# A change to a kernel

A Trainium2 kernel in Tile. Each change is traced through the code before it is run; then its result is given, and at the end why.

## The inputs

From the reference program:

~~~python
kernel_name = 'mk_gnn_preln_d1_gnn_r8_0cdbfd'
_drawn_inputs = setup_inputs
def setup_inputs(seed: int=0):
    np.random.seed(seed)
    _w = jnp.asarray
    def _rec_inputs():
        import jax
        import jax.numpy as jnp
        _gk = jax.random.key(seed)
        x = -0.0008691 + 1 * jax.random.normal(jax.random.fold_in(_gk, 1), (6250, 128), jnp.float32)
        _s = jax.random.randint(jax.random.fold_in(_gk, 2), (100000,), 0, 6250, jnp.int32)
        _d = jax.random.randint(jax.random.fold_in(_gk, 3), (100000,), 0, 6250, jnp.int32)
        _loop = jnp.arange(6250, dtype=jnp.int32)
        src = jnp.concatenate([_s, _d, _loop])
        dst = jnp.concatenate([_d, _s, _loop])
        _o = jnp.argsort(dst, stable=True)
        src = src[_o]
        dst = dst[_o]
        return (x, src, dst)
    x, src, dst = _rec_inputs()
    def _L0_gnn_setup():
        import jax, jax.numpy as jnp
        import numpy as np
        N_NODES = 1250
        N_EDGES = 80000
        IN_CH = 128
        OUT_CH = 128
        key = jax.random.key(seed)
        k1, k2, k3, k4 = jax.random.split(key, 4)
        x = jax.random.normal(k1, (N_NODES, IN_CH), dtype=jnp.float32)
        edge_index = jax.random.randint(k2, (2, N_EDGES), 0, N_NODES, dtype=jnp.int64)
        bound = 1.0 / np.sqrt(2 * IN_CH)
        W = jax.random.uniform(k3, (OUT_CH, 2 * IN_CH), dtype=jnp.float32, minval=-bound, maxval=bound)
        b = jax.random.uniform(k4, (OUT_CH,), dtype=jnp.float32, minval=-bound, maxval=bound)
        return {'x': x, 'W': W, 'b': b, 'edge_index': edge_index}
    _L0_gnn_all = _L0_gnn_setup()
    _L0_gnn_in = {k: v for k, v in _L0_gnn_all.items() if k in ('W', 'b')}
    del _L0_gnn_all
    return {'x': x, 'src': src, 'dst': dst, 'L0_gnn_W': _L0_gnn_in['W'], 'L0_gnn_b': _L0_gnn_in['b']}
def setup_inputs(seed=0):
    import zlib
    import numpy as np
    out = dict(_drawn_inputs(seed))
    spreads = {}
    factors = {}
    for name, (base, spread) in spreads.items():
        noise = np.random.default_rng([zlib.crc32(name.encode()), seed]).standard_normal(out[name].shape)
        drawn = base * np.exp(spread * noise) if base else spread * noise
        out[name] = jnp.asarray(drawn.astype(out[name].dtype))
    for name, factor in factors.items():
        out[name] = (out[name] * factor).astype(out[name].dtype)
    return out
~~~

## The kernel

This version passes the check below. Parts that the changes do not touch are left out, as marked.

~~~python
import math
from contextlib import ExitStack
import concourse.bass as bass
import concourse.tile as tile
from concourse import mybir
from concourse.masks import make_identity
F32 = mybir.dt.float32
F32R = mybir.dt.float32r
BF16 = mybir.dt.bfloat16
F16 = mybir.dt.float16
I32 = mybir.dt.int32
I16 = mybir.dt.int16
AF = mybir.ActivationFunctionType
ALU = mybir.AluOpType
PSUM = bass.MemoryType.PSUM
DRAM = bass.MemoryType.DRAM
P = 128
FMAX = float.fromhex("0x1.fffffep+127")
FMAXR = float.fromhex("0x1.ffep+127")
VMAX = 1.0e30
WMAX = 1.0e30
EPS = 1e-5
MAGIC = 12582912.0
L = 125
LD = 49
WIN = 1792
NBLK = WIN // P
REST = 512
PT = 411
NS = 432
POS = 44
U = 8
GB = 5
TL = 10
PL = TL // 2
SLOTS = 4
MID = 62
ONE = 50
SQ = 64
WN = 14
def divisor_near(n, target, most):
    return min((d for d in range(1, most + 1) if n % d == 0), key=lambda d: abs(d - target))
def gnn_kernel(tc, x, src, dst, W, b, out):
    nc = tc.nc
    N, C = x.shape
    E = src.shape[0]
    Q = N // L
    assert C == P and Q * L == N and Q <= ONE and P * LD >= N and E >= WIN
    SB = divisor_near(E, max(math.isqrt(E), 1 + E // 400), 2048)
    NB = E // SB
    assert NB <= 512
    NG = NS // U
    assert NS % U == 0
    GQ = 10
    LASTD = N - (P - 1) * LD
    PARTS = ((0, 112), (112, L))
    deg = E / N
    near = [min(max(round((P * i + P / 2) / deg - WN / 2), 0), LD - WN) for i in range(NBLK)]
    XD = LD - 3 * P * NBLK * 2 // (4 * C)
    V = nc.vector
    G_ = nc.gpsimd
    A_ = nc.scalar
    T_ = nc.tensor
    def at(ap, offset, pattern):
        return bass.AP(tensor=ap.tensor, offset=ap.offset + offset, ap=pattern)
    def gather(o, table, idx):
        G_.indirect_dma_start(out=o, out_offset=None, in_=table,
                              in_offset=bass.IndirectOffsetOnAxis(ap=idx, axis=0))
    with ExitStack() as ctx:
        const = ctx.enter_context(tc.tile_pool(name="const", bufs=1))
        dram = ctx.enter_context(tc.tile_pool(name="dram", bufs=1, space=DRAM))
        Bt = dram.tile([N + 1, C], F32, name="Bt")
        XA = dram.tile([N, C], F32, name="XA")
        ZC = 257
        NZ = -(-(PT * (P - 1) + NS) // (P * ZC))
        ODD = NZ * P * ZC
        assert ODD >= P * REST
        Lt = dram.tile([2 * ODD, 1], F32, name="Lt")
        Sz = dram.tile([2 * Q - 1, P], F16, name="Sz")
        Sm = dram.tile([2 * Q - 1, P], F16, name="Sm")
        So = dram.tile([2, P], F16, name="So")
        M = dram.tile([P * (NS + 1), C], F32, name="M")
        M_v = M.rearrange("(k p) c -> p k c", p=P)
        bad = const.tile([1, 1], I32, name="bad")
        ident = const.tile([P, P], F32, name="ident")
        wT = const.tile([P, 2 * C], F32, name="wT")
        bb = const.tile([L, C], F32, name="bb")
        eps = const.tile([L, 1], F32, name="eps")
        with ExitStack() as body:
            body.enter_context(tc.manual_schedule())
            keep = body.enter_context(tc.tile_pool(name="keep", bufs=1))
            identb = keep.tile([P, P], BF16, name="identb")
            nid = keep.tile([P, P], F32R, name="nid")
            Bp = keep.tile([L + 1, 2, Q, C], F32R, name="Bp")
            Sel = keep.tile([P, Q, P], F16, name="Sel")
            acc = keep.tile([P, Q * (L + 1)], F32, name="acc")
            IQ = keep.tile([P, Q, NBLK], BF16, name="IQ")
            IW = keep.tile([P, WN, NBLK], BF16, name="IW")
            IL = keep.tile([P, LD, NBLK], BF16, name="IL")
            T3 = keep.tile([P, 3, P, NBLK], BF16, name="T3")
            TQ, TD, TV = (T3[:, i] for i in range(3))
            Vb = [keep.tile([P, 512], F16, name=f"Vb{i}") for i in range(2)]
            Vsq = keep.tile([P, 512], F32, name="Vsq")
            zero = keep.tile([P, 2 * ZC], BF16, name="zero")
            rows = keep.tile([P, GB, U, C], F32, name="rows")
# ... lines 106 to 110 left out
            HX = keep.tile([P, Q * C], F32, name="HX")
            hx16 = HX.bitcast(BF16)
            lists = keep.tile([P, WIN // 2 + REST], F32, name="lists")
            ridx, slim = lists[:, :NS].bitcast(I32), lists[:, NS:2 * NS]
            sdl = lists[:, WIN // 2:]
            badc = keep.tile([P, 24], F32, name="badc")
            ones = keep.tile([P, P], F32, name="ones")
            nbias = keep.tile([P, LD + 1], F32, name="nbias")
            ends = keep.tile([P, LD + 1], F32, name="ends")
            has = keep.tile([P, LD], F32, name="has")
            part = keep.tile([P, LD], F32, name="part")
            S0 = keep.tile([P, 1], F32, name="S0")
            last_e = keep.tile([P, LD], I32, name="last_e")
            lane = keep.tile([P, 1], F32, name="lane")
            shift_c = keep.tile([P, 3], F32, name="shift_c")
# ... lines 126 to 129 left out
            SLOT = (P + 2 * WN) * NBLK
            NLP = P // 2
            def build(u):
                o = (u % SLOTS) * SLOT
                OHQ = hx16[:, o:o + P * NBLK].rearrange("p (q b) -> p q b", b=NBLK)
                o += P * NBLK
                w = WN
                if u == NLP - 1:
                    o, w = SLOTS * SLOT, LD
                OHD = hx16[:, o:o + 2 * w * NBLK].rearrange("p (l w b) -> p l w b", w=w, b=NBLK)
                hots[u] = [OHQ, OHD]
                iw = IW if w == WN else IL
                def over(T, n):
                    return T[:, 2 * u:2 * u + 2].rearrange("p l (o b) -> p l o b", o=1).to_broadcast([P, 2, n, NBLK])
                def cmp_q(a, z):
                    iq = IQ[:, a:z].rearrange("p (o q) b -> p o q b", o=1).to_broadcast([P, 2, z - a, NBLK])
                    oh = at(OHQ, a * NBLK, [list(OHQ.ap[0]), [SQ * NBLK, 2], [NBLK, z - a], [1, NBLK]])
                    V.tensor_tensor(oh, over(TQ, z - a), iq, ALU.is_equal)
                def cmp_d():
                    i = iw.rearrange("p (o w) b -> p o w b", o=1).to_broadcast([P, 2, w, NBLK])
                    V.tensor_tensor(OHD, over(TD, w), i, ALU.is_equal)
                def mul_d():
                    V.tensor_tensor(OHD, OHD, over(TV, w), ALU.mult)
                return [cmp_d, mul_d, lambda: cmp_q(0, 25), lambda: cmp_q(25, Q)]
            def mats(u, b0, b1, ps_v):
                t, lp = divmod(u, PL)
                n = cols[t]
                if lp == 0 and b0 == 0:
                    pvs[t] = ps_v[0].tile([P, 512], F32, name=ps_v[1])
                    T_.matmul(pvs[t][:, :n], zero[:, :P], zero[:, :n], start=True, stop=True)
                OHQ, OHD = hots[u]
# ... lines 161 to 166 left out
            def values(t, a, z):
                z = min(z, cols[t] // (2 * LD))
                pv, v, f = (m[:, :cols[t]].rearrange("q (p l d) -> q l p d", l=2, d=LD) for m in (pvs[t], Vb[t % 2], Vsq))
                for l in range(2):
                    r = slice(SQ * l, SQ * l + Q)
                    A_.activation(f[SQ:SQ + Q, l, a:z], pv[r, l, a:z], AF.Square, bias=shift_c[r, 1:2])
                    A_.activation(v[:Q, l, a:z], pv[r, l, a:z], AF.Identity, bias=shift_c[r, 0:1])
                w = slice(a * 2 * LD, z * 2 * LD)
                A_.activation(Vb[t % 2][SQ:SQ + Q, w], Vsq[SQ:SQ + Q, w], AF.Identity, bias=shift_c[SQ:SQ + Q, 2:3])
            Gt = [None] * NG
            state = {"gathered": 0, "ran": 0, "prev": None}
            def gather_group():
                i = state["gathered"]
                state["gathered"] = i + 1
                G = rows[:, i % GB]
                Gt[i] = G
                for j in range(U):
                    k = i * U + j
                    gather(G[:, j], Bt[:, :], ridx[:, k:k + 1])
            def stream_step():
# ... lines 187 to 191 left out
                G = Gt[i]
# ... lines 193 to 198 left out
            def more_rows(to):
                while True:
                    if state["gathered"] < NG and state["ran"] > (state["gathered"] - GB) * U + U:
                        gather_group()
                        continue
                    if state["ran"] < min(to, NS, state["gathered"] * U):
                        stream_step()
                        continue
                    break
            with ExitStack() as pre:
                pool = pre.enter_context(tc.tile_pool(name="pre", bufs=1))
                ps_d = pre.enter_context(tc.tile_pool(name="ps_d", bufs=1, space=PSUM))
                ps_t = pre.enter_context(tc.tile_pool(name="ps_t", bufs=2, space=PSUM))
                ps_m = pre.enter_context(tc.tile_pool(name="ps_m", bufs=2, space=PSUM))
                dup_ = ps_d.tile([P, 4, 512], F32, name="dup").rearrange("p b n -> p (b n)")
                dup, spare = dup_[:, :WIN], dup_[:, WIN:]
                lasts_i = pool.tile([1, NB], I32, name="lasts_i")
                with nc.allow_non_contiguous_dma(reason="one element of each block"):
                    A_.dma_start(lasts_i, at(dst, SB - 1, [[E, 1], [SB, NB]]))
                w_sb = pool.tile([P, 2 * C], F32, name="w_sb")
                nc.sync.dma_start(w_sb, W)
                nc.sync.dma_start(bb, at(b, 0, [[0, L], [1, C]]))
                bsrc = pool.tile([33, C], F32, name="bsrc")
# ... lines 222 to 227 left out
                def load_x(q0):
                    for p0, p1 in PARTS:
                        nc.sync.dma_start(xs[p0:p1, q0:q0 + GQ], x_l[p0:p1, q0:q0 + GQ])
                def after(e, a, q0):
                    e.tensor_copy(xs[:1, q0, :1], a[:1, :1])
                    if a.shape[0] == P:
                        e.tensor_copy(xs[96:L, q0, :1], a[96:L, :1])
                    load_x(q0)
# ... lines 236 to 241 left out
                thr = pool.tile([P, 1], F32, name="thr")
                KA = pool.tile([P, 64 + WIN], I16, name="KA")
                KB = pool.tile([P, 64 + WIN], I16, name="KB")
                negr = pool.tile([1, C], F32, name="negr")
                odd_i = pool.tile([P, 1], I32, name="odd_i")
                odd = pool.tile([P, 1], F32, name="odd")
                tri = pool.tile([P, P], F32, name="tri")
                rows_ = pool.tile([1, 4, P], F16, name="rows")
                crow = pool.tile([1, 2, P], F32, name="crow")
                shifts = pool.tile([P, 3], F32, name="shifts")
                onesb = pool.tile([P, 1], BF16, name="onesb")
# ... lines 253 to 266 left out
                G_.iota(lane, pattern=[[1, 1]], base=0, channel_multiplier=1, allow_small_or_imprecise_dtypes=True)
                for i, v in enumerate((float(L - MID), L - MID + 0.5, -0.25)):
                    G_.memset(shift_c[:, i:i + 1], v)
                G_.memset(onesb, 1.0)
                G_.iota(IQ, pattern=[[1, Q], [0, NBLK]], base=0, channel_multiplier=0, allow_small_or_imprecise_dtypes=True)
                G_.iota(IL, pattern=[[1, LD], [0, NBLK]], base=1, channel_multiplier=0, allow_small_or_imprecise_dtypes=True)
                V.memset(badc, 0.0)
                V.memset(KA[:, :64], -1.0)
                V.memset(KB[:, :64], -1.0)
                V.tensor_copy(identb, ident)
                nidb = pool.tile([P, P], BF16, name="nidb")
                V.tensor_scalar_mul(nid, ident, -1.0)
                V.tensor_scalar_mul(nidb, ident, -1024.0)
                V.tensor_scalar(odd_i, odd_i, 1, None, op0=ALU.bitwise_and)
                V.tensor_scalar(odd, odd_i, float(ODD), None, op0=ALU.mult)
                lasts_f = eqs[1][:1].bitcast(F32)[:, :NB]
                A_.copy(lasts_f, lasts_i)
                p = ps_m.tile([P, 512], F32, name="pm")
                T_.matmul(p[:, :NB], ones[:1, :], lasts_f, start=True, stop=True)
                junk = eqs[0]
                below = pool.tile([P, 1], F32, name="below")
                below_i = pool.tile([P, 1], I32, name="below_i")
                within = pool.tile([P, 1], F32, name="within")
                begin = pool.tile([P, 1], F32, name="begin")
                begin_i = pool.tile([P, 1], I32, name="begin_i")
                V.tensor_scalar(junk[:, :NB], p[:, :NB], thr, None, op0=ALU.is_lt, op1=ALU.add, accum_out=below)
                V.tensor_scalar_min(below, below, float(NB - 1))
                V.tensor_copy(below_i, below)
                blk = swin[:, :SB]
                gather(blk, dst.rearrange("(b s) -> b s", s=SB), below_i[:, 0:1])
                big = pool.tile([P, WIN], F32, name="big")
                blk_f = big[:, :SB]
                stats = pool.tile([L, Q, 6], F32, name="stats")
                mv = pool.tile([L, Q, 2], F32, name="mv")
                rstd = pool.tile([L, Q], F32, name="rstd")
                nmr = pool.tile([L, Q], F32, name="nmr")
                def moments(q0, q1):
                    for q in range(q0, q1):
                        V.bn_stats(stats[:, q], xs[:, q])
                    for q in range(q0, q1):
                        V.bn_aggr(mv[:, q], stats[:, q])
                def roots(q0, q1):
                    A_.activation(rstd[:, q0:q1], mv[:, q0:q1, 1], AF.Sqrt, bias=eps)
                def scales(q0, q1):
                    r = rstd[:, q0:q1]
                    V.reciprocal(r, r)
                    V.scalar_tensor_tensor(nmr[:, q0:q1], mv[:, q0:q1, 0], -1.0, r, op0=ALU.mult, op1=ALU.mult)
                w12 = pool.tile([P, C], F32, name="w12")
                bsel = pool.tile([P, L], F32R, name="bsel")
                brow = pool.tile([P, 2, C], F32R, name="brow")
                whi = pool.tile([P, 2 * C], F32R, name="whi")
                wlo = pool.tile([P, 2 * C], F32R, name="wlo")
                V.tensor_sub(w12, w_sb[:, :C], w_sb[:, C:])
                p = ps_m.tile([P, 512], F32, name="pm")
# ... lines 321 to 334 left out
                V.tensor_copy(blk_f, blk)
                V.tensor_scalar(junk[:, :SB], blk_f, thr, None, op0=ALU.is_lt, op1=ALU.add, accum_out=within)
                V.scalar_tensor_tensor(begin, below, float(SB), within, op0=ALU.mult, op1=ALU.add)
                V.tensor_scalar_min(begin, begin, float(E - WIN))
                V.tensor_copy(begin_i, begin)
                dwin = pool.tile([P, WIN], I32, name="dwin")
                gather(swin, src.rearrange("(e o) -> e o", o=1), begin_i[:, 0:1])
                gather(dwin, dst.rearrange("(e o) -> e o", o=1), begin_i[:, 0:1])
                scales(0, GQ)
                nthr = pool.tile([P, 1], F32, name="nthr")
# ... lines 345 to 351 left out
                for i in range(NBLK):
                    G_.iota(IW[:, :, i], pattern=[[1, WN]], base=near[i] + 1, channel_multiplier=0,
                            allow_small_or_imprecise_dtypes=True)
                G_.iota(nbias, pattern=[[-2, LD + 1]], base=-1, channel_multiplier=0,
                        allow_small_or_imprecise_dtypes=True)
                G_.memset(none, -FMAX)
                G_.affine_select(out=tri, in_=ones, compare_op=ALU.is_gt, fill=0.0, base=0, pattern=[[1, P]],
                                 channel_multiplier=-1)
                G_.iota(kk, pattern=[[1, REST]], base=1, channel_multiplier=0, allow_small_or_imprecise_dtypes=True)
                for q0 in range(GQ, Q, GQ):
                    after(G_, dwin, q0)
                zf = zero.bitcast(F32)
                for o in (0, ODD):
# ... lines 365 to 382 left out
                NP_ = Q // 2
                steps = [dict() for _ in range(NP_)]
                lhl = [pool.tile([P, 2, 2 * C], F32R, name=f"lhl{i}") for i in range(2)]
                def bo_of(k):
                    g, i = divmod(2 * k, GQ)
                    a = bos[:L, (g % 2) * GQ * C:(g % 2 + 1) * GQ * C].rearrange("l (q c) -> l q c", c=C)
                    return a, a[:, i:i + 2], i
                def slot(i, k):
                    a = (lw, *lhl)[i][:, k % 2]
                    return a.rearrange("l (j c) -> l j c", c=C)
                def ln_scale(k):
                    for j in range(2):
                        q = 2 * k + j
                        A_.activation(slot(0, k)[:L, j], xs[:, q], AF.Relu, scale=rstd[:, q:q + 1], bias=nmr[:, q:q + 1])
                def ln_turn(k):
                    st = steps[k]
                    st["pt"] = ps_t.tile([P, 2, P], F32, name="pt")
                    for j in range(2):
                        T_.matmul(st["pt"][:, j, :L + 1], slot(0, k)[:L + 1, j], ident[:L + 1, :L + 1], start=j == 0,
                                  stop=True, is_transpose=True, skip_group_check=True)
                    A_.copy(slot(1, k)[:, :, :L + 1], st["pt"][:, :, :L + 1])
                def ln_low(k):
                    st = steps[k]
                    T_.matmul(st["pt"][:, :, :L + 1], nid, slot(1, k)[:, :, :L + 1], start=False, stop=True,
                              skip_group_check=True)
                    A_.copy(slot(2, k)[:, :, :L + 1], st["pt"][:, :, :L + 1])
                def ln_mul(k):
                    st = steps[k]
                    st["pm"] = ps_m.tile([P, 2, 2 * C], F32, name="pm")
                    T_.matmul(st["pm"][:L, :, C:], bsel, brow, start=True, stop=True, skip_group_check=True)
                    for j in range(2):
                        hi, lo = (slot(i, k)[:, j, :L] for i in (1, 2))
                        for a, w in ((hi, whi), (hi, wlo), (lo, whi), (lo, wlo)):
                            T_.matmul(st["pm"][:L, j], a, w, start=False, stop=True, skip_group_check=True)
                    bo, b2, i = bo_of(k)
                    A_.copy(Bp[:L, 0, 2 * k:2 * k + 2], st["pm"][:L, :, :C])
                    A_.copy(b2, st["pm"][:L, :, :C])
                    A_.copy(xs[:, 2 * k:2 * k + 2], st["pm"][:L, :, C:])
                    if i + 2 == GQ:
                        q0 = 2 * k + 2 - GQ
                        for p0, p1 in PARTS:
                            nc.sync.dma_start(Bt_l[p0:p1, q0:q0 + GQ], bo[p0:p1])
                            G_.dma_start(XA_l[p0:p1, q0:q0 + GQ], xs[p0:p1, q0:q0 + GQ], accum_op=ALU.add)
                def ln_rest(k):
                    st = steps[k]
                    T_.matmul(st["pm"][:L, :, :C], nid[:L, :L], Bp[:L, 0, 2 * k:2 * k + 2], start=False, stop=True,
                              skip_group_check=True)
                    A_.copy(Bp[:L, 1, 2 * k:2 * k + 2], st["pm"][:L, :, :C])
                ln_steps = NP_ + 4
                state["ln"] = 0
                def ln_to(n):
                    while state["ln"] < min(n, ln_steps):
                        k = state["ln"]
                        state["ln"] = k + 1
                        for f, d in ((ln_rest, 4), (ln_mul, 3), (ln_low, 2), (ln_turn, 1), (ln_scale, 0)):
                            if 0 <= k - d < NP_:
                                f(k - d)
                dlc = pool.tile([P, WIN], BF16, name="dlc")
                selfm = KB[:, :WIN].bitcast(BF16)
                v16 = lists[:, :WIN // 2].bitcast(BF16)
                q16 = pool.tile([P, WIN], BF16, name="q16")
                out_ = TV.rearrange("p s b -> p (s b)")
                V.tensor_scalar(big, swin, (1 - Q) * 0.5, 1.0 / Q, op0=ALU.add, op1=ALU.mult)
                V.tensor_scalar(v16, big, MAGIC, -MAGIC, op0=ALU.add, op1=ALU.add)
                V.scalar_tensor_tensor(q16, v16, float(-Q), swin, op0=ALU.mult, op1=ALU.add)
                V.tensor_scalar(dlc, dwin, nthr, 0.5, op0=ALU.add, op1=ALU.max)
                V.tensor_scalar_min(dlc, dlc, LD + 0.5)
                V.scalar_tensor_tensor(KA[:, 64:], dlc, 128.0, q16, op0=ALU.mult, op1=ALU.add)
                V.tensor_copy(KB[:, 64:], KA[:, 63:63 + WIN])
                ln_to(4)
                A_.activation(out_, dlc, AF.Square, bias=shifts[:, 0:1])
                A_.activation(out_, out_, AF.Relu, bias=shifts[:, 1:2])
                sl16 = sh_.bitcast(BF16)[:, :WIN]
                A_.activation(sl16, swin, AF.Identity, bias=nthr)
                srci = big.bitcast(I32)
                A_.activation(srci, swin, AF.Identity, bias=1.0)
                worth = v16
                A_.activation(worth, v16, AF.Identity, bias=shifts[:, 2:3])
                def turned(s_, t):
                    for b0 in range(0, NBLK, 8):
                        g = min(8, NBLK - b0)
                        pt = ps_t.tile([P, 8, P], BF16, name="ptb", tag="pt")
                        for j in range(g):
                            T_.transpose(pt[:, j], s_[:, (b0 + j) * P:(b0 + j + 1) * P], identb)
                        A_.copy(t[:, :, b0:b0 + g], pt[:, :g].rearrange("p b l -> p l b"))
                def count(m, e, first=False, last=False):
                    for c0 in range(0, WIN, 512):
                        c1 = min(c0 + 512, WIN)
                        T_.matmul(dup[:, c0:c1], m, e[:, c0:c1], start=first, stop=last)
                for s in range(1, POS + 1):
                    e = eqs[s % 3]
                    if s in (12, 24):
                        turned(*((q16, TQ) if s == 12 else (dlc, TD)))
                    if s == POS:
                        V.memset(e[:, :POS], 0.0)
                        V.tensor_tensor(e[:, POS:], dlc[:, POS:], dlc[:, :WIN - POS], ALU.is_equal)
                    else:
                        i1 = KB[:, 65 - s:65 - s + WIN] if s % 2 else KA[:, 64 - s:64 - s + WIN]
                        V.tensor_tensor(e, KA[:, 64:], i1, ALU.is_equal)
                    count(identb, e, first=s == 1)
                    for g, s0 in ((1, 1), (2, 9), (3, 17), (4, 25)):
                        if s == s0:
                            moments(g * GQ, (g + 1) * GQ)
                            roots(g * GQ, (g + 1) * GQ)
                        if s == s0 + 2:
                            scales(g * GQ, (g + 1) * GQ)
                    ln_to(4 + 14 * max(s - 3, 0) // (POS - 6))
                V.tensor_tensor(selfm, dlc, sl16, ALU.is_equal)
                count(nidb, out_)
                count(nidb, selfm, last=True)
                A_.mul(pk, dlc, 8192.0)
                G_.tensor_tensor(pk, pk, srci, ALU.add)
                ln_to(ln_steps - 4)
                res = KA[:, :WIN].bitcast(BF16)
                csum = big
                V.tensor_scalar(res, dup, 0.0, None, op0=ALU.is_gt)
                first = out_
                A_.activation(first, dup, AF.Square)
                A_.activation(first, first, AF.Relu, scale=-1.0, bias=1.0)
                move = dup.bitcast(I32)
                V.tensor_tensor_scan(csum, onesb.to_broadcast([P, WIN]), res, 0.0, op0=ALU.add, op1=ALU.subtract)
                V.scalar_tensor_tensor(sh_, csum, float(1 << 19), res, op0=ALU.mult, op1=ALU.mult)
                nres = pool.tile([P, 1], F32, name="nres")
                ncap = pool.tile([P, 1], F32, name="ncap")
                V.tensor_tensor(pk, pk, sh_, ALU.bitwise_or)
                V.tensor_scalar(nres, csum[:, WIN - 1:WIN], -1.0, float(WIN), op0=ALU.mult, op1=ALU.add)
                V.tensor_scalar_min(ncap, nres, float(REST))
                T_.matmul(spare[:, :1], tri, ncap, start=True, stop=True)
                ln_to(ln_steps)
                where_i = pool.tile([P, 1], I32, name="where_i")
                for i in range(11):
                    s = 1 << i
                    if s >= WIN:
                        break
                    parts = ((0, WIN - s),)
                    if s == 512:
                        parts = ((0, REST), (1024, min(1024 + REST, WIN - s)))
                    elif s == 1024:
                        parts = ((0, REST),)
                    for a, z in parts:
                        V.tensor_scalar(move[:, a:z], pk[:, a + s:z + s], 1 << (19 + i), None, op0=ALU.bitwise_and)
                        V.copy_predicated(pk[:, a:z], move[:, a:z], pk[:, a + s:z + s])
                    if i == 8:
                        V.tensor_scalar_add(S0, spare[:, :1], 0.0)
                        V.tensor_tensor(where_i, S0, odd, ALU.add)
                lv, lf = big[:, :REST], big[:, REST:2 * REST]
                li, ld = sh_[:, :REST], sh_[:, REST:2 * REST]
                V.tensor_scalar(ld, pk[:, :REST], 13, 63, op0=ALU.logical_shift_right, op1=ALU.bitwise_and)
                V.tensor_tensor(lf[:, 1:], ld[:, 1:], ld[:, :REST - 1], ALU.not_equal)
                V.memset(lf[:, :1], 1.0)
                V.tensor_scalar(li, pk[:, :REST], 8191, None, op0=ALU.bitwise_and)
                V.scalar_tensor_tensor(lf, lf, 0.5, li, op0=ALU.subtract, op1=ALU.mult)
                V.scalar_tensor_tensor(lv, kk, nres, lf, op0=ALU.is_le, op1=ALU.mult)
                G_.indirect_dma_start(out=Lt[:, :], out_offset=bass.IndirectOffsetOnAxis(ap=where_i[:, 0:1], axis=0),
                                      in_=lv, in_offset=None)
                pl = [big[:, 2 * REST:2 * REST + NS], KA.bitcast(F32)[:, :NS]]
                for a, o in zip(pl, (0, ODD)):
                    nc.sync.dma_start(a, at(Lt, o, [[PT, P], [1, NS]]))
                val = q16
                V.tensor_tensor(val, first, worth, ALU.mult)
                turned(val, TV)
                V.tensor_scalar(li.bitcast(F32), kk, nres, 63.0, op0=ALU.is_gt, op1=ALU.mult)
                V.tensor_tensor(sdl, ld, li.bitcast(F32), ALU.max)
                V.memset(acc[:, N:], 0.0)
                for v in Vb:
                    G_.memset(v[96:], 0.0)
                    G_.memset(v[32:64], 1.0)
                for i in range(SLOTS):
                    for o in (Q, SQ + Q):
                        V.memset(hx16[:, i * SLOT + o * NBLK:i * SLOT + (o + SQ - Q) * NBLK], 0.0)
                V.tensor_tensor(pl[0], pl[0], pl[1], ALU.add)
                V.tensor_scalar_mul(slim, pl[0], -2.0)
                V.scalar_tensor_tensor(ridx, slim, -1.0, slim, op0=ALU.mult, op1=ALU.max)
                V.tensor_scalar_mul(slim, slim, 1.0e34)
                for _ in range(GB):
# ... lines 558 to 564 left out
                    for f in build(u):
                        f()
                    mats(u, 0, NBLK, (ps_m, "pm"))
                values(0, 3, PL)
                for f in build(PL):
                    f()
                same, junk = KA[:, :WIN].bitcast(BF16), KB[:, :WIN].bitcast(BF16)
                V.tensor_tensor(same[:, 1:], dlc[:, 1:], dlc[:, :WIN - 1], ALU.not_equal)
                V.tensor_tensor(same[:, 1:], same[:, 1:], selfm[:, :WIN - 1], ALU.mult)
                V.tensor_scalar(same[:, :1], dlc[:, WIN - 1:], float(LD), None, op0=ALU.is_le)
                V.tensor_tensor(same[:, :1], same[:, :1], selfm[:, WIN - 1:], ALU.mult)
                A_.activation(same, same, AF.Copy, accum_out=badc[:, 8:9])
                V.scalar_tensor_tensor(junk[:, 1:], dwin[:, 1:], 1.0, dwin[:, :WIN - 1], op0=ALU.mult, op1=ALU.is_lt,
                                       accum_out=badc[:, 0:1])
                V.tensor_scalar(badc[:, 1:2], nres, float(REST), None, op0=ALU.is_gt)
                fin_ = KB.bitcast(F32)[:, :2 * C]
                def bounded(t, n_, m_, c):
                    for v, op, o in ((VMAX, ALU.is_lt, badc[:m_, c:c + 1]), (-VMAX, ALU.is_gt, badc[:m_, c + 1:c + 2])):
                        V.tensor_scalar(fin_[:m_, :n_], t, v, None, op0=op, op1=ALU.add, accum_out=o)
                        V.tensor_scalar(o, o, -1.0, float(n_), op0=ALU.mult, op1=ALU.add)
                nrow = pool.tile([1, P], F32, name="nrow")
                p = ps_m.tile([P, 512], F32, name="pm")
                T_.matmul(p[:1, :P], begin, ident, start=True, stop=True)
                T_.matmul(p[:1, P:2 * P], ncap, ident, start=True, stop=True)
                V.tensor_copy(nrow, p[:1, P:2 * P])
                V.tensor_tensor(nrow[:, :P - 1], nrow[:, :P - 1], nrow[:, 1:], ALU.add)
                V.tensor_scalar(nrow[:, :P - 1], nrow[:, :P - 1], float(REST), None, op0=ALU.is_lt, op1=ALU.add,
                                accum_out=badc[:1, 10:11])
                one_row = KB[:1].bitcast(F32)
                bs = one_row[:, 512:512 + 2 * P - 1]
                V.tensor_copy(bs[:, :P], p[:1, :P])
                V.tensor_tensor(bs[:, P:], bs[:, 1:P], bs[:, :P - 1], ALU.subtract)
                V.tensor_scalar(one_row[:, :P - 1], bs[:, P:], float(WIN), None, op0=ALU.is_ge, op1=ALU.add,
                                accum_out=badc[:1, 3:4])
                V.tensor_scalar(badc[:1, 4:5], bs[:, P - 1:P], float(E - WIN), None, op0=ALU.is_lt)
                V.tensor_scalar(badc[:1, 6:7], bs[:, 0:1], 0.0, None, op0=ALU.is_gt)
                fl = pool.tile([P, 2 * NBLK], F32, name="fl")
                dl_b = dlc.rearrange("p (b s) -> p b s", s=P)
                V.tensor_tensor(fl[:, :NBLK], dl_b[:, :, 0], IW[:, 0], ALU.is_lt)
                V.tensor_scalar_min(fl[:, NBLK:], dl_b[:, :, P - 1], float(LD))
                V.tensor_tensor(fl[:, NBLK:], fl[:, NBLK:], IW[:, WN - 1], ALU.is_gt)
                V.tensor_reduce(badc[:, 9:10], fl, axis=mybir.AxisListType.X, op=ALU.add)
                V.tensor_scalar(fl[:, :1], thr, float((P - 2) * LD), None, op0=ALU.is_lt)
                V.tensor_tensor(badc[:, 9:10], badc[:, 9:10], fl[:, :1], ALU.mult)
                V.tensor_scalar(fl[:, :1], thr, float((P - 1) * LD), None, op0=ALU.is_lt)
                V.tensor_scalar(fl[:, :1], fl[:, :1], float(LD - LASTD), float(LASTD), op0=ALU.mult, op1=ALU.add)
                V.tensor_tensor(badc[:, 8:9], badc[:, 8:9], fl[:, :1], ALU.not_equal)
                bounded(mv[:, :, 1], Q, L, 16)
                bounded(w_sb, 2 * C, P, 18)
                bounded(bb, C, L, 20)
            with ExitStack() as main:
                fin1 = main.enter_context(tc.tile_pool(name="fin1", bufs=1))
                mid = ExitStack()
                mid2 = mid.enter_context(ExitStack())
                ohp = mid2.enter_context(tc.tile_pool(name="ohp", bufs=5))
                two = mid2.enter_context(tc.tile_pool(name="two", bufs=2))
                ps_z = mid2.enter_context(tc.tile_pool(name="ps_z", bufs=3, space=PSUM))
                ps_s = mid2.enter_context(tc.tile_pool(name="ps_s", bufs=2, space=PSUM))
                ps_v = mid2.enter_context(tc.tile_pool(name="ps_v", bufs=1, space=PSUM))
                plan = {}
                def at_pair(t, i, f):
                    plan.setdefault((t, i), []).append(f)
# ... lines 627 to 637 left out
                        def piece(u=u, j=j):
                            if j == 0:
                                plan[u] = build(u)
                            plan[u][j]()
                        at_pair(t, 5 * r + j, piece)
                pairs = [(t, i) for t in range(len(tiles)) for i in range(0, Q, 2)]
                def one_hots(t, i):
                    n = cols[t]
                    both = []
                    for j in range(2):
                        z = ps_z.tile([P, 512], F32, name="z")
                        oh = ohp.tile([L + 1, TL * LD], F32R, name="oh")
                        T_.matmul(z[:, :n], Sel[:, Q - 1 - i - j], Vb[t % 2][:, :n], start=True, stop=True)
                        A_.activation(oh[:, :n], z[:L + 1, :n], AF.Relu)
                        both.append(oh)
                    return both
                def self_edges(q0):
                    pt = ps_z.tile([P, 512], F32, name="z")[:, :2 * (L + 1)].rearrange("c (j l) -> c j l", l=L + 1)
                    for j in range(2):
                        for e in range(2):
                            T_.matmul(pt[:, j], Bp[:L, e, q0 + j], nid[:L, :L + 1], start=e == 0, stop=e == 1)
                    A_.activation(acc[:, :N].rearrange("c (l q) -> c l q", q=Q)[:, :, q0:q0 + 2],
                                  pt[:, :, :L].rearrange("c j l -> c l j"), AF.Copy, scale=-1.0)
                oh = one_hots(*pairs[0])
                acc2 = None
                dump = fin1.tile([P, REST], BF16, name="dump")
                two_ = fin1.tile([P, LD], F32, name="two_")
# ... lines 665 to 669 left out
                xa0 = fin1.tile([P, XD, C], F32, name="xa")
                xa1 = t3f[:, :(LD - XD) * C].rearrange("p (d c) -> p d c", c=C)
                def xa_of(d0, d1):
                    return xa0[:, d0:d1] if d1 <= XD else xa1[:, d0 - XD:d1 - XD]
                def load_xa(d0, d1):
                    for e, d2, d3, p0, p1 in ((nc.sync, d0, min(d1, LASTD), 0, 112), (A_, d0, min(d1, LASTD), 112, P),
                                              (nc.sync, max(d0, LASTD), d1, 0, 112), (A_, max(d0, LASTD), d1, 112, P - 1)):
                        if d2 < d3:
                            e.dma_start(xa_of(d2, d3)[p0:p1],
                                        at(XA, (p0 * LD + d2) * C, [[LD * C, p1 - p0], [1, (d3 - d2) * C]]))
                def steps_until(k):
                    return min(NS, NS * max(k + 1 - wait, 0) // (until - wait))
                for k, (t, i) in enumerate(pairs):
                    n = cols[t]
                    c0 = tiles[t][0] * LD
                    if i == 0:
                        acc2 = two.tile([P, 2, TL * LD], F32, name="acc2")
                    for f in plan.get((t, i // 2), ()):
                        f()
                    nxt = one_hots(*pairs[k + 1]) if k + 1 < len(pairs) else None
                    ps = ps_s.tile([P, 2, 512], F32, name="ps")
                    for j in range(2):
# ... lines 692 to 699 left out
                    elif i == 0:
                        o = acc[:, c0:c0 + n].rearrange("c (o n) -> c o n", o=1).to_broadcast([P, 2, n])
                        V.tensor_tensor(a, ps[:, :, :n], o, ALU.max)
                    else:
                        V.tensor_tensor(a, a, ps[:, :, :n], ALU.max)
                    more_rows(steps_until(k))
                    oh = nxt
                    if k == Q // 2 - 1:
                        V.tensor_tensor(acc[:, c0:c0 + n], acc[:, c0:c0 + n], acc2[:, 0, :n], ALU.max)
                        V.tensor_tensor(acc[:, c0:c0 + n], acc[:, c0:c0 + n], acc2[:, 1, :n], ALU.max)
                    elif i == Q - 2:
                        V.tensor_tensor(acc[:, c0:c0 + n], acc2[:, 0, :n], acc2[:, 1, :n], ALU.max)
                    if i == 0 and t in (len(tiles) // 2, len(tiles) - 1):
                        load_xa(*((0, XD) if t < len(tiles) - 1 else (XD, LD)))
                    if t in (1, 2):
                        c = (t - 1) * (Q // 2) + i // 2
                        A_.activation(dump, sdl, AF.Sign, scale=2.0, bias=nbias[:, c:c + 1], accum_out=ends[:, c:c + 1])
                    if t == 3 and i == 0:
                        V.tensor_scalar(ends, ends, -0.5, 0.5 * REST, op0=ALU.mult, op1=ALU.add)
                        V.tensor_scalar(ends, ends, S0, None, op0=ALU.add)
                        s_, e_ = ends[:, :LD], ends[:, 1:]
                        V.tensor_tensor(has, e_, s_, ALU.is_gt)
                        V.tensor_scalar(part, s_, float(-(PT // 2)), 1.0 / PT, op0=ALU.add, op1=ALU.mult)
                        V.tensor_scalar(part, part, MAGIC, -MAGIC, op0=ALU.add, op1=ALU.add)
                        V.tensor_scalar(part, part, float(P - 1), None, op0=ALU.min)
                        V.scalar_tensor_tensor(e_, part, float(-PT), e_, op0=ALU.mult, op1=ALU.add)
                        V.tensor_tensor(e_, e_, has, ALU.mult)
                        V.tensor_scalar(two_, e_, float(NS), None, op0=ALU.is_gt, op1=ALU.add, accum_out=badc[:, 11:12])
                        V.tensor_scalar(e_, e_, float(NS), None, op0=ALU.min)
                        V.tensor_scalar(part, part, 0.0, lane, op0=ALU.max, op1=ALU.subtract)
                        V.tensor_tensor(part, part, has, ALU.mult)
                        V.tensor_scalar(part, part, lane, None, op0=ALU.add)
                        V.scalar_tensor_tensor(has, e_, float(P), part, op0=ALU.mult, op1=ALU.add)
                        V.tensor_copy(last_e, has)
                    if state["ran"] == NS and len(Rg) == 1:
# ... lines 735 to 741 left out
                fin = mid.enter_context(tc.tile_pool(name="fin", bufs=1))
                ps_f = mid.enter_context(tc.tile_pool(name="ps_f", bufs=4, space=PSUM))
                p = ps_f.tile([P, 4, P], F32, name="pf")
                T_.matmul(p[:1, 0, :24], ones[:, :1], badc, start=True, stop=True)
                bsum = fin.tile([1, 1], F32, name="bsum")
                V.tensor_reduce(bsum, p[:1, 0, :24], axis=mybir.AxisListType.X, op=ALU.add)
                V.tensor_copy(bad, bsum)
                acc_v = acc[:, :P * LD].rearrange("c (p d) -> c d p", d=LD)
                for R, (d0, d1) in zip(Rg, groups):
                    for j0 in range(d0, d1, 4):
                        j1 = min(j0 + 4, d1)
                        p = ps_f.tile([P, 4, P], F32, name="pf")
# ... lines 754 to 767 left out
        EB = divisor_near(E, P, P)
        beyond = nc.values_load(bad[0:1, 0:1], min_val=0, max_val=1 << 24)
        with tc.If(beyond > 0):
            with tc.tile_pool(name="any", bufs=1) as pool, tc.tile_pool(name="any2", bufs=2) as work, \
                    tc.tile_pool(name="ps_a", bufs=2, space=PSUM) as ps_a:
                BT = pool.tile([P, N], F32, name="BT")
                best = pool.tile([P, N], F32, name="best")
                V.memset(best, -FMAX)
                for n in range(Q):
                    t = work.tile([L, C], F32, name="t")
                    nc.sync.dma_start(t, Bt[1 + n * L:1 + (n + 1) * L, :])
                    p = ps_a.tile([P, P], F32, name="pa")
                    T_.transpose(p[:, :L], t, ident[:L, :L])
                    V.tensor_copy(BT[:, n * L:(n + 1) * L], p[:, :L])
                sd = pool.tile([1, 2, EB], I32, name="sd")
# ... lines 783 to 790 left out
                for n in range(Q):
                    R = work.tile([L, C], F32, name="R")
                    a = work.tile([L, C], F32, name="a")
                    xo = work.tile([L, C], F32, name="xo")
                    none = work.tile([L, C], F32, name="none")
                    mask = work.tile([L, C], I32, name="mask")
                    st = work.tile([L, 8], F32, name="st")
                    hT = work.tile([P, P], F32, name="hT")
# ... lines 799 to 804 left out
                    p = ps_a.tile([P, P], F32, name="pa")
                    T_.transpose(p[:, :L], a, ident[:L, :L])
                    A_.activation(hT[:, :L], p[:, :L], AF.Relu)
                    p = ps_a.tile([P, P], F32, name="pa")
                    T_.matmul(p[:L], hT[:, :L], wT[:, C:], start=True, stop=True)
                    V.tensor_tensor(a, p[:L], bb, ALU.add)
                    p = ps_a.tile([P, P], F32, name="pa")
# ... lines 812 to 818 left out
_INS = ["x", "src", "dst", "L0_gnn_W", "L0_gnn_b"]
def kernel(**inputs):
# ... lines 821 to 825 left out
    for name in _INS:
        a = np.ascontiguousarray(inputs[name])
        arrays[f"in_{name}"] = a
        args.append(nc.dram_tensor(f"in_{name}", a.shape, mybir.dt.from_np(a.dtype), kind="ExternalInput").ap())
    args.append(nc.dram_tensor("out_x", inputs["x"].shape, F32, kind="ExternalOutput").ap())
# ... lines 831 to 835 left out
~~~

## The check

Each version is built for the chip and then run in the instruction-level simulator with its race detector on. The run must end, and the outputs must be finite and agree with the reference within bounds. A version can fail by a data race, a semaphore race, a deadlock, NaN or inf, wrong values, a read of memory that it has not written, or a refusal by the build. The simulator fills memory that was never written with NaN and refuses most reads of bytes that still belong to an earlier tile. Tile gives a tile its slot at its first write; tiles of one tag take their slots in the order in which the code first writes them, while other ready work may be reordered; a deadlock over slots is found when the kernel is built. The race detector takes semaphore waits and drains, with what follows from them, as order. Queue order serves between TensorE's matmuls and transposes, except in the row-tile case below; on another engine it does not order a compute instruction's write after an earlier compute instruction's read, whatever the distance. It also counts as data races, when nothing orders them, two engines on one PSUM bank and 32-partition quadrant, reads included; two matmuls from different row tiles of one tiling mode into one bank and quadrant; and two Pool instructions in which different Q7 cores both read or both write the same 16 partitions, the cores being counted from each operand's start partition. A wait on an engine's compute instruction covers its earlier compute instructions. Most reads of SBUF or PSUM bytes last written under another tensor's name are refused, padding included.

## Change 1, to the kernel above

~~~diff
--- before.py
+++ after.py
@@ -438,10 +438,9 @@
                             if 0 <= k - d < NP_:
                                 f(k - d)
                 dlc = pool.tile([P, WIN], BF16, name="dlc")
-                selfm = KB[:, :WIN].bitcast(BF16)
                 v16 = lists[:, :WIN // 2].bitcast(BF16)
                 q16 = pool.tile([P, WIN], BF16, name="q16")
-                out_ = TV.rearrange("p s b -> p (s b)")
+                out_ = selfm = TV.rearrange("p s b -> p (s b)")
                 V.tensor_scalar(big, swin, (1 - Q) * 0.5, 1.0 / Q, op0=ALU.add, op1=ALU.mult)
                 V.tensor_scalar(v16, big, MAGIC, -MAGIC, op0=ALU.add, op1=ALU.add)
                 V.scalar_tensor_tensor(q16, v16, float(-Q), swin, op0=ALU.mult, op1=ALU.add)
@@ -454,8 +453,7 @@
                 A_.activation(out_, out_, AF.Relu, bias=shifts[:, 1:2])
                 sl16 = sh_.bitcast(BF16)[:, :WIN]
                 A_.activation(sl16, swin, AF.Identity, bias=nthr)
-                srci = big.bitcast(I32)
-                A_.activation(srci, swin, AF.Identity, bias=1.0)
+                A_.activation(big, swin, AF.Identity, bias=1.0)
                 worth = v16
                 A_.activation(worth, v16, AF.Identity, bias=shifts[:, 2:3])
                 def turned(s_, t):
@@ -471,35 +469,30 @@
                         T_.matmul(dup[:, c0:c1], m, e[:, c0:c1], start=first, stop=last)
                 for s in range(1, POS + 1):
                     e = eqs[s % 3]
-                    if s in (12, 24):
-                        turned(*((q16, TQ) if s == 12 else (dlc, TD)))
                     if s == POS:
                         V.memset(e[:, :POS], 0.0)
                         V.tensor_tensor(e[:, POS:], dlc[:, POS:], dlc[:, :WIN - POS], ALU.is_equal)
                     else:
                         i1 = KB[:, 65 - s:65 - s + WIN] if s % 2 else KA[:, 64 - s:64 - s + WIN]
                         V.tensor_tensor(e, KA[:, 64:], i1, ALU.is_equal)
-                    count(identb, e, first=s == 1)
+                    count(identb, e, first=s == 1, last=s == POS)
+                    if s == 6:
+                        count(nidb, out_)
+                    if s == 9:
+                        V.tensor_tensor(selfm, dlc, sl16, ALU.is_equal)
+                        count(nidb, selfm)
                     for g, s0 in ((1, 1), (2, 9), (3, 17), (4, 25)):
                         if s == s0:
                             moments(g * GQ, (g + 1) * GQ)
                             roots(g * GQ, (g + 1) * GQ)
                         if s == s0 + 2:
                             scales(g * GQ, (g + 1) * GQ)
-                    ln_to(4 + 14 * max(s - 3, 0) // (POS - 6))
-                V.tensor_tensor(selfm, dlc, sl16, ALU.is_equal)
-                count(nidb, out_)
-                count(nidb, selfm, last=True)
-                A_.mul(pk, dlc, 8192.0)
-                G_.tensor_tensor(pk, pk, srci, ALU.add)
+                    ln_to(4 + 6 * s // POS)
+                V.scalar_tensor_tensor(pk, dlc, 8192.0, big, op0=ALU.mult, op1=ALU.add)
                 ln_to(ln_steps - 4)
                 res = KA[:, :WIN].bitcast(BF16)
                 csum = big
                 V.tensor_scalar(res, dup, 0.0, None, op0=ALU.is_gt)
-                first = out_
-                A_.activation(first, dup, AF.Square)
-                A_.activation(first, first, AF.Relu, scale=-1.0, bias=1.0)
-                move = dup.bitcast(I32)
                 V.tensor_tensor_scan(csum, onesb.to_broadcast([P, WIN]), res, 0.0, op0=ALU.add, op1=ALU.subtract)
                 V.scalar_tensor_tensor(sh_, csum, float(1 << 19), res, op0=ALU.mult, op1=ALU.mult)
                 nres = pool.tile([P, 1], F32, name="nres")
@@ -520,8 +513,8 @@
                     elif s == 1024:
                         parts = ((0, REST),)
                     for a, z in parts:
-                        V.tensor_scalar(move[:, a:z], pk[:, a + s:z + s], 1 << (19 + i), None, op0=ALU.bitwise_and)
-                        V.copy_predicated(pk[:, a:z], move[:, a:z], pk[:, a + s:z + s])
+                        V.tensor_scalar(sh_[:, a:z], pk[:, a + s:z + s], 1 << (19 + i), None, op0=ALU.bitwise_and)
+                        V.copy_predicated(pk[:, a:z], sh_[:, a:z], pk[:, a + s:z + s])
                     if i == 8:
                         V.tensor_scalar_add(S0, spare[:, :1], 0.0)
                         V.tensor_tensor(where_i, S0, odd, ALU.add)
@@ -538,8 +531,14 @@
                 pl = [big[:, 2 * REST:2 * REST + NS], KA.bitcast(F32)[:, :NS]]
                 for a, o in zip(pl, (0, ODD)):
                     nc.sync.dma_start(a, at(Lt, o, [[PT, P], [1, NS]]))
+                same = junk = KB[:, :WIN].bitcast(BF16)
+                V.tensor_tensor(same[:, 1:], dlc[:, 1:], dlc[:, :WIN - 1], ALU.not_equal)
+                V.tensor_tensor(same[:, 1:], same[:, 1:], selfm[:, :WIN - 1], ALU.mult)
+                V.tensor_scalar(same[:, :1], dlc[:, WIN - 1:], float(LD), None, op0=ALU.is_le)
+                V.tensor_tensor(same[:, :1], same[:, :1], selfm[:, WIN - 1:], ALU.mult)
+                A_.activation(same, same, AF.Copy, accum_out=badc[:, 8:9])
                 val = q16
-                V.tensor_tensor(val, first, worth, ALU.mult)
+                V.scalar_tensor_tensor(val, dup, 0.0, worth, op0=ALU.is_equal, op1=ALU.mult)
                 turned(val, TV)
                 V.tensor_scalar(li.bitcast(F32), kk, nres, 63.0, op0=ALU.is_gt, op1=ALU.mult)
                 V.tensor_tensor(sdl, ld, li.bitcast(F32), ALU.max)
@@ -568,12 +567,6 @@
                 values(0, 3, PL)
                 for f in build(PL):
                     f()
-                same, junk = KA[:, :WIN].bitcast(BF16), KB[:, :WIN].bitcast(BF16)
-                V.tensor_tensor(same[:, 1:], dlc[:, 1:], dlc[:, :WIN - 1], ALU.not_equal)
-                V.tensor_tensor(same[:, 1:], same[:, 1:], selfm[:, :WIN - 1], ALU.mult)
-                V.tensor_scalar(same[:, :1], dlc[:, WIN - 1:], float(LD), None, op0=ALU.is_le)
-                V.tensor_tensor(same[:, :1], same[:, :1], selfm[:, WIN - 1:], ALU.mult)
-                A_.activation(same, same, AF.Copy, accum_out=badc[:, 8:9])
                 V.scalar_tensor_tensor(junk[:, 1:], dwin[:, 1:], 1.0, dwin[:, :WIN - 1], op0=ALU.mult, op1=ALU.is_lt,
                                        accum_out=badc[:, 0:1])
                 V.tensor_scalar(badc[:, 1:2], nres, float(REST), None, op0=ALU.is_gt)
~~~

### Trace

1. The hunks, in order.
 - Hunk 1: `selfm` leaves `KB` and becomes one view with `out_`, both `TV` (`T3[:, 2]`).
 - Hunk 2: the `I32` view `srci` goes; ScalarE writes `swin + 1` into `big` as F32.
 - Hunk 3: the `turned` calls at `s in (12, 24)` go; `count(nidb, out_)` moves to s = 6; `selfm` and its count move to s = 9; `last=` moves to s = POS; `ln_to` paces slower; `pk` comes from one VectorE instruction; `first` and `move` go.
 - Hunk 4: the shift mask moves from PSUM `dup` to `sh_`.
 - Hunk 5: the `same` block moves up before `turned(val, TV)`, in `KB`; `val` is taken from `dup` directly.
 - Hunk 6: the old `same` block goes; `junk` still names `KB`.

2. `out_` and `selfm` sharing `TV`. The `out_` data are written by two ScalarE activations before the loop and read by `count(nidb, out_)` at s = 6. At s = 9 `V.tensor_tensor(selfm, dlc, sl16, ALU.is_equal)` overwrites the same bytes. This is a VectorE write after a TensorE read of one tile, so Tile's access history puts a semaphore there. `sl16` lives in `sh_`, first overwritten after the loop by `V.scalar_tensor_tensor(sh_, csum, ...)`. The last `selfm` reads are in the moved `same` block, before `turned(val, TV)` rewrites `TV`. The values survive long enough.

3. The accumulation in `dup`. At s = 1 `first=True` starts all four chunks: 0-512, 512-1024, 1024-1536, 1536-1792, one bank each. At s = 6 and s = 9 two extra counts per chunk run with start and stop false. At s = 44 stop is set. All 46 contributions are in before `res` reads `dup`. The sum is the same as before, in another order, of small integers and multiples of 256, exact in fp32.

4. Does `spare` damage `dup`, which is now read later? `T_.matmul(spare[:, :1], tri, ncap, start=True, stop=True)` writes column 1792, in the bank of `dup[:, 1536:1792]`. The Trainium skill's PSUM page says a `first_mm` matmul clears only written bits in the bank and leaves unwritten bytes readable. No later matmul targets `dup`, so `val` sees the finished counts. Tile serialises same-bank accesses of two engines. Closed.

5. `V.scalar_tensor_tensor(val, dup, 0.0, worth, op0=ALU.is_equal, op1=ALU.mult)` has one PSUM input, which VectorE allows. Earlier `first` was relu(1 - dup²), equal to 1 only at zero for integers, so the result agrees. `worth` is `v16`, F32 words 0 to 895 of `lists`; `slim` and `ridx` cover words 0 to 863 and are written after `val`. `sdl` starts at word 896. No clobber.

6. `pk`. The largest `dlc` is 49.5, and 49.5 × 8192 = 405504; adding at most 6250 gives about 411754, below 2^24 and exact in fp32. `big` is written by ScalarE before the loop, and `csum` reuses it after `pk` reads it. The `bitwise_or` with `sh_` then uses bits from 19 upward; 411754 is below 524288. Fine. The mask in `sh_`: its old contents are consumed by the `bitwise_or` before the shift loop, and each trip writes `sh_[:, a:z]` and then reads the same range. `li` and `ld` come after the loop. Fine.

7. `ln_to` pacing. `4 + 6 * s // POS` is 4 at s = 1, 7 at s = 22 and 10 at s = 44. k = 5 needs group 1's roots and `scales`, done at s = 3, and n = 6 comes at s = 15. After the loop `ln_to(25)` and `ln_to(29)` finish, with all `scales` done by s = 27. Nothing is read early. `ln_mul` is printed in full enough for this.

8. `same` in `KB`. `KB` was last read as `i1` in the loop at s = 43. `same[:, 1:]` and `same[:, :1]` are written before the accumulating copy reads them. `junk` and `fin_` rewrite it later under the same tile name, and `pl[1]` is in `KA`, disjoint. Closed.

9. What did the removed lines `turned(*((q16, TQ) if s == 12 else (dlc, TD)))` supply? `turned(s_, t)` transposes 14 blocks in groups of 8 and 6 and writes `t[:, :, b0:b0 + g]` by `A_.copy`. Those were the printed writes of `T3[:, 0]` and `T3[:, 1]`. In the new file the only `turned` call printed is `turned(val, TV)`, which writes `T3[:, 2]`. The hunk offsets are consistent with no addition elsewhere: -7 before hunk 5, -1 after it, and line 568 becomes 567.

10. Who reads them? `build(u)` does `cmp_d` with `over(TD, w)`, for u = 0 taking `T3[:, 1, 0:2]`, and `cmp_q` with `over(TQ, z - a)`, taking `T3[:, 0, 0:2]`. `for f in build(u): f()` runs in the pre phase for the first tile, then `build(PL)`, then the remaining u from `plan` in the middle. Middle and last trips (u = 63) read the same unwritten slices. `val = q16` overwrites the source too, so a later transpose of the old `q16` could not be made.

11. Could another line fill those bytes? The definitions of `swin`, `pk`, `sh_` and `eqs` are left out, so an alias of `T3` under its own name cannot be excluded. `xa1` uses `t3f` only much later. If nothing aliases, `cmp_d` for u = 0 reads never-written SBUF. If some scratch lies there, the comparisons meet stale integers, the one-hots are wrong and the output values are wrong. Neither way holds the transposed `q16` and `dlc`.

12. Weighing. Every other hunk closes. The riskiest of those, `dup` read after `spare`, closes on bits being cleared without data. The lost transposes into `TQ` and `TD` are certain on every schedule and are met at the first `cmp_d` of `build(0)`. The forecast is a read of memory never written, with wrong values as the lesser alternative if an unseen scratch view lies over `T3`.

Verdict before the run: it reads memory that it has not written, or goes out of bounds (chance of passing: 3 in 100).

### Result

The version read memory that it had not written, or went out of bounds.

~~~text
RuntimeError: Attempt to read data for sbuf tensor T3_85 (id: 19) accessed memory that's uninitialized
~~~

## Trying a fix

Steps 9 to 11 found this fault: the message's uninitialized `T3_85` is the tile `T3`, whose `TQ` and `TD` slices lost their fills. The repair must transpose `q16` before `val` overwrites it, and `dlc` before `build(0)`; the former loop positions supply that.

~~~diff
--- before.py
+++ after.py
@@ -470,4 +470,6 @@
                 for s in range(1, POS + 1):
                     e = eqs[s % 3]
+                    if s in (12, 24):
+                        turned(*((q16, TQ) if s == 12 else (dlc, TD)))
                     if s == POS:
                         V.memset(e[:, :POS], 0.0)
~~~

Both slices are filled before `build(0)`, while `q16` and `dlc` are intact. The `ptb` tiles share two slots with `pt`; the slower pacing leaves one `pt` awaiting `ln_low`, as in the passing kernel, so one slot can serve the transposes in turn. The late read of `dup` after the matmul into `spare` becomes exposed, but its data stay in place. A pass is likely. Chance of passing: 88 in 100.

The patched version passed the check.

The run bears out that `TQ` and `TD` lacked their fills, which were restored together and not tried one by one, and that the change's other hunks pass together, though none was tested alone; the patched version was not run on a chip. The patch cures the fault: both slices hold transposed data again. It gives up the deletion of the two loop calls. By the printed code, they could also stand after the loop, before `val` overwrites `q16`, since `dlc` keeps its value.

## Why change 1 failed

The rule comes from the check: bytes that a VectorE instruction reads, as `cmp_d` does here, must be written before they are read. In the passing kernel the calls at s = 12 and s = 24 protected these reads.

A chip would be harmed too (not run). By the printed code nothing puts the transposed `q16` and `dlc` there, so `IQ`, `IW` and `IL` would be compared with leftover bytes and the one-hots would be wrong.

The trace in hindsight. The forecast was right. Step 9 decided it, by asking which writes the deleted `turned` lines supplied and checking the hunk offsets for an addition elsewhere (-7, then -1). Step 10 followed the unwritten slices to `cmp_d`. Both steps hold.

Recounted: 44 + 2 = 46 counts per chunk; 49.5 × 8192 + 6250 = 411754, below 524288; `ln_to` gets 4, 7 and 10 at s = 1, 22 and 44.

Step 11 rested on left-out definitions of `swin`, `pk`, `sh_` and `eqs`, and kept open an alias over `T3`. The message settles that for the refused read: its bytes were uninitialized. Step 10's u = 0 is inferred, since that loop's header is left out. The patched version passed, so no second fault showed behind the first, the late read of `dup` included.

To carry over. When a change deletes a call that writes memory, list the slices that the call wrote, and find for each one that is still read a remaining write before its first reader, slice by slice where one tensor holds several views.
